# A change to a kernel

A Trainium2 kernel in raw Bass. Each change is traced through the code before it is run; then its result is given, and at the end why.

## The inputs

From the reference program:

~~~python
kernel_name = 'mk_flamingo_gated_d2_seqx_r4_41f237'
~~~

The reference program's inputs, by name, type and shape:

~~~text
x: float32 [2, 1024, 256]
ctx_1024: float32 [2, 77, 256]
fside_BxSxS2_0: float32 [2, 1024, 77]
g_xattn: float32 [2]
g_ffn: float32 [2]
L0_xattn_w_q: float32 [256, 256]
L0_xattn_w_k: float32 [256, 256]
L0_xattn_w_v: float32 [256, 256]
L0_xattn_w_o: float32 [256, 256]
L0_ffn_w1: float32 [1024, 256]
L0_ffn_w2: float32 [256, 1024]
L1_xattn_Wq: float32 [256, 256]
L1_xattn_bq: float32 [256]
L1_xattn_Wk: float32 [256, 256]
L1_xattn_bk: float32 [256]
L1_xattn_Wv: float32 [256, 256]
L1_xattn_bv: float32 [256]
L1_xattn_Wo: float32 [256, 256]
L1_xattn_bo: float32 [256]
L1_xattn_distance_scaling: float32 []
L1_ffn_router_w: float32 [8, 256]
L1_ffn_router_b: float32 [8]
L1_ffn_w1: float32 [8, 256, 1024]
L1_ffn_b1: float32 [8, 1024]
L1_ffn_w2: float32 [8, 1024, 256]
L1_ffn_b2: float32 [8, 256]
L1_ffn_gamma: float32 [256]
L1_ffn_beta: float32 [256]
~~~

## The kernel

This version passes the check below. Parts that the changes do not touch are left out, as marked.

~~~python
import numpy as np
from contextlib import ExitStack
import concourse.bass as bass
from concourse import mybir
F32, F16 = mybir.dt.float32, mybir.dt.float16
ALU = mybir.AluOpType
ACT = mybir.ActivationFunctionType
AX = mybir.AxisListType
B, S, D, H, KEYS, HID = 2, 1024, 256, 16, 77, 1024
HD = D // H
N = B * S
NT = N // 128
UR = 256
NU = N // UR
# ... lines 15 to 48 left out
def build(nc, io):
    es = ExitStack()
    with es:
# ... lines 52 to 109 left out
        qb = sb("qb", [128, NQ, GH, DK, UR], F16)
        vo = sb("vo", [KR, B, 2, TPH, SLOTS, VW], F16)
        vlo = sb("vlo", [KR, B, 2, TPH, SLOTS, HD], F16)
        wsum = sb("wsum", [128, 2]); ws = sb("ws", [128, 2]); wrs = sb("wrs", [128, 2, 2])
        xTf = sb("xTf", [128, NU, DK, UR])
        xTs = xTf[:, :, :, :].rearrange("p u c r -> p (u c r)").bitcast(F16).rearrange(
            "p (u a c r) -> p u a c r", u=NU, a=2, c=DK)
        q = [sb(f"q_{p}", [128, 2, DK, UR], F16) for p in ("hi", "lo")]
        mx = sb("mx", [128, 2, H + 128]);
        mT = sb("mT", [H, 2, UR], F16)
        p32b = sb("p32", [128, 4 * 2 * UR])
        p32 = p32b[0:KR, :].rearrange("p (n t r) -> p n t r", n=4, t=2)
        pp = [sb(f"pp_{p}", [128, 2 * 2 * TPH * UR], F16) for p in ("hi", "lo")]
        ph, pl = [t[0:KR, :].rearrange("p (a t r) -> p a t r", a=2, t=2 * TPH) for t in pp]
        rec = sb("rec", [128, 2, H])
        o32 = sb("o32", [128, 2, 2, D])
        oTf = sb("oTf", [128, 2, DK, UR])
        oTs = oTf[:, :, :, :].rearrange("p u c r -> p (u c r)").bitcast(F16).rearrange(
            "p (u a c r) -> p u a c r", u=2, a=2, c=DK)
        xn = sb("xn", [128, 2, 2, D]); xnk = tw_raw[:, :, :].rearrange("p a (t d) -> p (a t) d", d=D)
        st = sb("st", [128, 4, 2, 6]); mv = sb("mv", [128, 4, 2, 2]); lns = sb("lns", [128, 4, 8, 2])
        am = sb("am", [128, 3, 2]); dq1 = sb("dq1", [128, NT])
        h32, hq1 = [space[:, i * 2 * HID:(i + 1) * 2 * HID].rearrange("p (j n) -> p j n", j=2) for i in (0, 1)]
        hq = [hq1, p32b[:, :].rearrange("p (j n) -> p j n", j=2)]
        ham = sb("ham", [128, 3, 2]); dq2 = sb("dq2", [128, NT])
        hqT = wspace[:, 1].rearrange("p a b c -> p (a b c)").bitcast(F16).rearrange("p (a j c r) -> p a j c r", a=2, j=2, c=FK)
        eh32 = h32[:, :, :].rearrange("p a (b c r) -> p (a b) c r", b=2, c=2)
        ehT = [t[:, 0:2 * FK * UR].rearrange("p (a c r) -> p a c r", a=2, c=FK) for t in pp]
        y32, xgb = [hq1[:, i, :].rearrange("p (a j d) -> p a j d", a=2, j=2) for i in (0, 1)]
        def psum(name, banks):
            return es.enter_context(nc.psum_tensor(name, [128, banks, 512], F32))
        psD2, psBE, psA = psum("psD", 2), psum("psBE", 2), psum("psA", 4)
        psD = [psD2[:, i, :] for i in range(2)]
        psQ, psV, psX = psA[:, 0, :], psA[:, 1:3, :], psA[:, 3, :]
        psG = psA[:, 2, :]
        def spread(w):
            return w[:, :, :].rearrange("p k (c g r) -> p (k c) r g", c=DK, g=GH)
        def spreaded(w):
            return w[:, :, :].rearrange("p k (c r g) -> p (k c) r g", c=DK, g=GH)
# ... lines 149 to 155 stand in the diff
            return {1: psG, 3: psA[:, 1, :], 5: psA[:, 1, :]}.get(u, psX)
        def itb(l, u):
            return psX if l == 0 and u >= NU - 4 else psQ
        def acc_(u):
            return psA[:, 2 - u % 2, :]
        def eps_(n):
            return (psD2[:, 0, :], psD2[:, 1, :], psBE[:, 0, :], psBE[:, 1, :])[n % 4]
        d_x = [sem(f"d_x{u}") for u in range(NU)]
        d_ctx = sem("d_ctx"); d_row = sem("d_row"); d_col = sem("d_col")
        d_w = {k: sem(f"d_w{k[1]}{k[0]}") for k in wraw}
        d_tw1 = sem("d_tw1"); d_tw2 = sem("d_tw2"); d_ew1 = sem("d_ew1"); d_ew2 = sem("d_ew2")
        d_dist = sem("d_dist")
        d_out = [sem(f"d_out{i}") for i in (0, 1)]
        s_const = sem("s_const")
        s_gate = sem("s_gate"); s_gsc = sem("s_gsc")
        s_abs = sem("s_abs"); s_wsp = sem("s_wsp"); s_ws = sem("s_ws"); s_tw = sem("s_tw");
        s_spl = sem("s_spl"); s_wkp = sem("s_wkp"); s_wqp = sem("s_wqp")
        s_sph = sem("s_sph")
        s_kp = sem("s_kp"); s_km = sem("s_km"); s_k32 = sem("s_k32"); s_v32 = sem("s_v32"); s_vp = sem("s_vp"); s_v = sem("s_v")
        s_vop = sem("s_vop"); s_vo = sem("s_vo"); s_kt = sem("s_kt")
        d_ktb = sem("d_ktb"); d_bb = sem("d_bb"); d_q = [sem(f"d_q{i}") for i in range(NQ)]
        s_ln = sem("s_ln"); s_bt = sem("s_bt"); s_bm = sem("s_bm"); s_bias = sem("s_bias")
        c_dve = sem("c_dve"); c_pool = sem("c_pool")
        n_dve, n_pool = [0], [0]
        s_var = sem("s_var"); s_rs = sem("s_rs")
        class Stage:
            def __init__(self, tag, names):
                self.s = {n: sem(f"{n}_{tag}") for n in names.split()}
            def __getitem__(self, n):
                return self.s[n]
        A = [Stage(f"a{l}", "pq pm pmT psc ppv poT pwo pxT qhi qlo mx mTc exp phi plo norm oTh oTl res fac app xn dq q1 xTh xTl")
             for l in (0, 1)]
        F = Stage("f0", "pm1 phT pm2 pxT gelu amax q1 hTc res xn xb xTh")
        E = Stage("f1", "half pm1 pm2 relu hlo y fac xgb xb out")
        L0 = Stage("l0", "fac xn pxT xT")
        C_ONES, C_ID, C_KTB, C_SEL, C_VM, C_ID16, C_IDM = range(1, 8)
        def ge(eng, s, n):
            if n > 0:
                eng.wait_ge(s, n)
# ... lines 195 to 432 left out
        def _(act):
# ... lines 434 to 444 left out
            def tables_v(l):
                act.wait_ge(s_vp, l + 1)
                ge(act, s_v, l)
                a_(v32[:, :, :], psA[0:KEYS, 1 - l, :].rearrange("p (b d) -> p b d", b=B), ACT.Copy,
                   scale=SV).then_inc(s_v32, 1)
            def xT_hi(stage, u, bank=psX):
                act.wait_ge(stage["pxT"], u + 1)
                a_(xTs[:, u, 0, :, :], bank[:, :].rearrange("p (c r) -> p c r", c=DK), ACT.Copy).then_inc(stage["xTh"], 1)
# ... lines 453 to 554 left out
                    i = a_(xn[:, u % 2, j, :], xn[:, u % 2, j, :], ACT.Identity, scale=am[:, 2, j:j + 1],
                           bias=epsc[:, 4:5])
                i.then_inc(a["q1"], 1)
            def shifts(l, u):
                a = A[l]
                act.wait_ge(a["pmT"], u + 1)
                ge(act, a["psc"], 5 * (u - 1))
                a_(mT[:, u % 2, :], psBE[0:H, 0, 0:UR], ACT.Identity, scale=1.0 / SM,
                   bias=epsc[0:H, 6:7]).then_inc(a["mTc"], 1)
            def exponent(l, u, r):
                a, n = A[l], 5 * u + r
                if 0 <= u < NU:
                    act.wait_ge(a["psc"], n + 1)
                    ge(act, a["plo"], n - 3)
                    a_(p32[:, n % 4, :, :], psD[n % 2][0:KR, :].rearrange("p (t r) -> p t r", t=2),
                       ACT.Exp, scale=1.0 / SSC).then_inc(a["exp"], 1)
            def high(l, u, r):
                a, n = A[l], 5 * u + r
                if 0 <= u < NU:
                    act.wait_ge(a["exp"], n + 1)
                    ge(act, a["ppv"], 2 * (u - 1))
                    a_(ph[:, u % 2, 2 * r:2 * r + 2, :], p32[:, n % 4, :, :], ACT.Copy).then_inc(a["phi"], 1)
            def attn_slot(l, s):
                a = A[l]
                for r in range(6):
                    if l == 0:
                        setup(s, r)
                    if l == 1 and s in (3, 4) and r in (1, 4):
                        expert_weights(s, r)
                    u, k = (s - 2, r + 3) if r < 2 else (s - 1, r - 2)
                    if r < 5:
                        exponent(l, u, k)
                        high(l, *((u, k - 1) if k > 0 else (u - 1, 4)))
                    if r == 1 and 0 <= s - 5 < NU:
                        if l == 0:
                            u = s - 5
                            act.wait_ge(a["pxT"], u + 1)
                            a_(xTs[:, u, 0, :, :],
                               itb(l, u)[:, 0:256].bitcast(F16).rearrange("p (c r) -> p c r", c=DK),
# ... lines 594 to 605 stand in the diff
                        queries_hi(l, s + 1)
                    if l == 0 and r == 4 and s == NU - 1:
# ... lines 608 to 616 stand in the diff
                if l == 0 and 0 <= s - 4 < NU:
                    rounded(s - 4)
                if l == 0 and s == NU + 1:
                    ternary_transposed(0, (0,))
                if l == 0 and s > NU + 1:
                    ternary_transposed(s - NU - 1)
                if s < NU:
                    shifts(l, s)
            def ternary_hidden(u, halves=(0, 1)):
                f = F
                if u < NU:
                    for j in halves:
                        n = 2 * u + j
                        act.wait_ge(f["pm1"], n + 1)
                        act.wait_ge(A[0]["dq"], u + 1)
                        if n == 0:
                            act.wait_ge(s_bias, 2)
                        if u > 0:
                            act.wait_ge(f["amax"], u)
                            act.wait_ge(f["q1"], 2 * u)
                        a_(h32[:, j, :], hps(n), ACT.Gelu, scale=dq1[:, n:n + 1]).then_inc(f["gelu"], 1)
            def ternary_rounded(u):
                f = F
                for j in (0, 1):
                    n = 2 * u + j
                    act.wait_ge(f["amax"], u + 1)
                    ge(act, f["phT"], n - 3)
                    a_(hq[u % 2][:, j, :], h32[:, j, :], ACT.Identity, scale=ham[:, 2, j:j + 1],
                       bias=epsc[:, 4:5]).then_inc(f["q1"], 1)
            def ternary_transposed(u, halves=(0, 1)):
                f = F
                if 0 <= u < NU:
                    for j in halves:
                        act.wait_ge(f["phT"], 2 * u + j + 1)
                        ge(act, f["pm2"], u - 1)
                        a_(hqT[:, u % 2, j, :, :], hTps(j), ACT.Identity, bias=epsc[:, 5:6]).then_inc(f["hTc"], 1)
            def ternary_first(s):
                ternary_hidden(s)
# ... lines 655 to 661 stand in the diff
                    act.wait_ge(f["pxT"], u + 1)
                    a_(xTf[:, u, :, :].rearrange("p c r -> p (c r)"), psX[:, :], ACT.Copy).then_inc(f["xTh"], 1)
            def ternary_slot(s):
                ternary_first(s)
                ternary_second(s)
            def expert_hidden(u, steps=range(4)):
                e = E
                if u == 0:
                    act.wait_ge(s_spl, 5)
                act.wait_ge(A[1]["ppv"], min(2 * (NU - 1 + u), 2 * NU))
                ge(act, e["pm2"], u - 1)
                for r in steps:
                    n = 4 * u + r
                    act.wait_ge(e["pm1"], n + 1)
                    ge(act, e["hlo"], n - 3)
                    for i2 in (0, 1):
                        c = 2 * r + i2
                        i = a_(ehT[0][:, u % 2, c, :], eps_(n)[:, i2 * UR:(i2 + 1) * UR], ACT.Relu,
                               scale=1.0 / SW, bias=b1s[:, c:c + 1])
                        i = a_(eh32[:, n % 4, i2, :], eps_(n)[:, i2 * UR:(i2 + 1) * UR], ACT.Relu,
                               scale=1.0 / SW, bias=b1s[:, c:c + 1])
                    i.then_inc(e["relu"], 1)
            queries_hi(0, 0)
            ln0_transposed(1)
            tables_v(0)
            for s in range(NU + 1):
                attn_slot(0, s)
                if s < 3:
                    ln0_transposed(2 * s + 2)
                if s == 2:
                    ln0_applied(7)
            for s in range(1, 5):
                attn_slot(0, NU + s)
                ternary_second(s)
            for s in range(5, NU + 1):
                ternary_slot(s)
            queries_hi(1, 0)
            attn_slot(1, 0)
            ternary_slot(NU + 1)
# ... lines 701 to 714 left out
        def _(dve):
# ... lines 716 to 741 left out
            def xT_lo(stage, u, bank=psX):
                dve.wait_ge(stage["xTh"], u + 1)
                v.tensor_tensor(xTs[:, u, 1, :, :], bank[:, :].rearrange("p (c r) -> p c r", c=DK),
                                xTs[:, u, 0, :, :], ALU.subtract).then_inc(stage["xTl"], 1)
            def split_keys(l):
                dve.wait_ge(s_k32, l + 1)
                link(v.tensor_copy(ksp[0][:, :, :], k32[:, :, :]))
                link(v.tensor_tensor(ksp[1][:, :, :], k32[:, :, :], ksp[0][:, :, :], ALU.subtract))
            def keys_masked(l):
                ge(dve, d_ktb, 3 * 16 * l)
                for p in (0, 1):
                    for r in (0, 1):
                        i = v.tensor_scalar(km[:, p, :, r * KEYS:(r + 1) * KEYS],
                                            ksp[p][:, :, :].rearrange("p c (b k) -> p (c b) k", b=B), pmask[:, r:r + 1],
                                            None, ALU.mult)
                i.then_inc(s_km, 1)
# ... lines 758 to 764 left out
            def tables_v(l, step):
                if step == 0:
                    dve.wait_ge(s_v32, l + 1)
                    ge(dve, s_vop, 4 * l)
                    link(v.tensor_copy(vsp[0][:, :, 0:D], v32[:, :, :]))
                    v.tensor_tensor(vsp[1][:, :, 0:D], v32[:, :, :], vsp[0][:, :, 0:D], ALU.subtract).then_inc(s_v, 1)
                    return
                b, hf = divmod(step - 1, 2)
                dve.wait_ge(s_vop, 4 * l + step)
                for p in (0, 1):
                    src = (psG, psX)[l][0:KR, p * 240:(p + 1) * 240].rearrange("p (t s d) -> p t s d", t=TPH, s=SLOTS)
                    i = v.tensor_tensor((vo, vlo)[p][:, b, hf, :, :, 0:HD], src,
                                        vm[:, :, :].unsqueeze(3).to_broadcast([KR, TPH, SLOTS, HD]), ALU.mult)
                i.then_inc(s_vo, 1 + l)
                if l == 0:
                    v.tensor_scalar(vo[:, b, hf, :, :, HD], vm[:, :, :], SM * SONE, None, ALU.mult).then_inc(s_vo, 1)
# ... lines 781 to 799 left out
            split_keys(0)
            for i in range(2):
                keys_high(0, i)
            keys_masked(0)
# ... lines 804 to 884 left out
                v.scalar_tensor_tensor(x_u, psX[:, :].rearrange("p (j d) -> p j d", j=2), gsc[:, l:l + 1], x_u,
                                       ALU.mult, ALU.add).then_inc(a["res"], 1)
            def residual_stats(l, u, ln):
                dve.wait_ge(A[l]["res"], u + 1)
                stats(ln + u, xs[:, 2 * u:2 * u + 2, :])
            def queries_lo(l, u):
                a = A[l]
                dve.wait_ge(a["qhi"], u + 1)
                if l == 0:
                    i = v.scalar_tensor_tensor(q[1][:, u % 2, :, :].rearrange("p c r -> p (c r)"), psQ[:, :], SW,
                                               q[0][:, u % 2, :, :].rearrange("p c r -> p (c r)"), ALU.mult, ALU.subtract)
                for c in range(DK):
                    if l == 1:
                        i = v.scalar_tensor_tensor(q[1][:, u % 2, c, :], psQ[:, c * UR:(c + 1) * UR], bqs[:, c:c + 1],
                                                   q[0][:, u % 2, c, :], ALU.add, ALU.subtract)
                i.then_inc(a["qlo"], 1)
            def divide(l, u):
                a = A[l]
                dve.wait_ge(a["ppv"], 2 * u + 2)
                ge(dve, a["poT"], u - 1)
                banks = psV[:, :, 0:H * VW].rearrange("p j (h c) -> p j h c", c=VW)
                link(v.reciprocal(rec[:, :, :], banks[:, :, :, HD]))
                v.tensor_tensor(o32[:, u % 2, :, :].rearrange("p j (h d) -> p j h d", h=H), banks[:, :, :, 0:HD],
                                rec[:, :, :].unsqueeze(3).to_broadcast([128, 2, H, HD]), ALU.mult).then_inc(a["norm"], 1)
            def attn_slot(l, s, ln):
                a = A[l]
                for r in range(6):
                    j, k = divmod(r, 3)
                    if s < NU:
                        n = 6 * s + r
                        hn = (6, 6, 4)[k]
                        dve.wait_ge(a["pm"], n + 1)
                        if r == 0:
                            ge(dve, a["pmT"], s - 1)
                        pairs = mx[:, s % 2, j * H:(j + 1) * H].rearrange("p (e q) -> p q e", e=2)
                        v.tensor_reduce(pairs[:, MP[k][0]:MP[k][1]:MP[k][2], :],
                                        psBE[:, n % 2, 0:hn * KEYS].rearrange("p (q e k) -> p q e k", e=2, k=KEYS),
                                        AX.X, ALU.max).then_inc(a["mx"], 1)
                    if r == 0 and 0 <= s - 3 < NU:
# ... lines 924 to 930 stand in the diff
                    if r == 5 and s + 1 < NU:
                        queries_lo(l, s + 1)
                    u = s - 3
                    if r == 3 and l == 1 and 0 <= u < NU:
                        dve.wait_ge(a["oTh"], u + 1)
                        v.tensor_tensor(oTs[:, u % 2, 1, :, :], psX[:, :].rearrange("p (c r) -> p c r", c=DK),
                                        oTs[:, u % 2, 0, :, :], ALU.subtract).then_inc(a["oTl"], 1)
                    if r == 4 and l == 0 and 0 <= s - 4 < NU:
                        quantise(l, s - 4)
                    if r in (2, 4) and l == 1 and NU < s < NU + 3:
                        expert_hidden(s - NU - 1, (r - 2, r - 1))
                    if l == 0 and s < 4:
                        ln0_steps(s, r)
                    if l == 0 and s == 3 and r in (0, 2, 5):
                        small_columns(r)
                    if l == 0 and s == 1 and 1 <= r < 5:
                        if r == 1:
                            dve.wait_ge(s_const, C_VM)
                        tables_v(l, r)
                    if l == 0 and s == 4 and r == 0:
                        ternary_scales()
                    later_stages(l, s, r)
                if 0 <= s - 3 < NU:
                    residual(l, s - 3)
                if l == 0 and s == NU + 2:
                    residual_stats(l, s - 3, ln)
                if l == 0 and s == 7:
                    bias_low(0)
            def ternary_first(s):
                f = F
                u = s
                if u < NU:
                    g = ham
                    for j in (0, 1):
                        n = 2 * u + j
                        dve.wait_ge(f["gelu"], n + 1)
                        i = v.tensor_reduce(g[:, 0, j:j + 1], h32[:, j, :], AX.X, ALU.max, apply_absolute_value=True)
                    link(i)
                    for j in (0, 1):
                        i = v.tensor_scalar(g[:, 1, j:j + 1], g[:, 0, j:j + 1], EPS, 1.0 / 127.0, ALU.max, ALU.mult)
                    link(i)
                    ge(dve, f["q1"], 2 * u)
                    v.reciprocal(g[:, 2, :], g[:, 1, :]).then_inc(f["amax"], 1)
                    for j in (0, 1):
                        n = 2 * u + j
                        v.tensor_scalar(dq2[:, n:n + 1], g[:, 1, j:j + 1], ws[:, 1:2], gate[:, 2:3], ALU.mult, ALU.mult)
                if 5 <= s < 9:
                    if s == 5:
                        dve.wait_ge(A[0]["ppv"], 2 * NU)
                    tables_v(1, s - 4)
            def ternary_second(s):
                f = F
                u = s - 2
                if 0 <= u < NU:
                    x_u = xs[:, 2 * u:2 * u + 2, :]
                    dve.wait_ge(f["pm2"], u + 1)
                    for j in (0, 1):
                        n = 2 * u + j
                        i = v.scalar_tensor_tensor(x_u[:, j, :], psG[:, j * D:(j + 1) * D], dq2[:, n:n + 1],
                                                   x_u[:, j, :], ALU.mult, ALU.add)
                    i.then_inc(f["res"], 1)
                    dve.wait_ge(f["res"], u + 1)
                    stats(2 * NU + u, x_u)
            def ternary_slot(s):
                ternary_first(s)
                ternary_second(s)
# ... lines 997 to 1018 left out
                y = y32[:, u % 2, j, :]
                if j == 0:
                    dve.wait_ge(e["half"], 1)
                    dve.wait_ge(e["xb"], u + 1)
                    dve.wait_ge(d_out[u % 2], 16 * (u // 2))
                else:
                    dve.wait_ge(e["pm2"], u + 1)
                acc = acc_(u)[:, 0:D] if j == 0 else psX[:, D:2 * D]
                link(v.scalar_tensor_tensor(y, xnk[:, 2 * u + j, :], SY / SX, acc, ALU.mult, ALU.add))
                link(v.bn_stats(st[:, n % 4, j, :], y))
                link(v.bn_aggr(mv[:, n % 4, j, :], st[:, n % 4, j, :]))
                v.tensor_scalar(lns[:, n % 4, 0, j:j + 1], mv[:, n % 4, j, 1:2], EPS * SY * SY, None,
                                ALU.add).then_inc(s_var, 1)
            def expert_norm_half(j):
                e, u = E, NU - 1
                n = 4 * NU + u
                y = y32[:, u % 2, j, :]
                dve.wait_ge(e["fac"], u + 1 + j)
                link(v.scalar_tensor_tensor(y, y, mv[:, n % 4, j, 0:1], gg[:, :], ALU.subtract, ALU.mult))
                dve.wait_ge(e["xgb"], u + 1)
                v.scalar_tensor_tensor(y, y, lns[:, n % 4, 5, j:j + 1], xgb[:, u % 2, j, :],
                                       ALU.mult, ALU.add).then_inc(e["out"], 1)
            def expert_norm(u):
                e = E
                n = 4 * NU + u
                y = y32[:, u % 2, :, :]
                dve.wait_ge(e["fac"], u + 1)
                for j in (0, 1):
                    i = v.scalar_tensor_tensor(y[:, j, :], y[:, j, :], mv[:, n % 4, j, 0:1], gg[:, :], ALU.subtract, ALU.mult)
                link(i)
                dve.wait_ge(e["xgb"], u + 1)
                for j in (0, 1):
                    i = v.scalar_tensor_tensor(y[:, j, :], y[:, j, :], lns[:, n % 4, 5, j:j + 1], xgb[:, u % 2, j, :],
                                               ALU.mult, ALU.add)
                i.then_inc(e["out"], 1)
            queries_lo(0, 0)
            for s in range(NU + 1):
                attn_slot(0, s, NU)
                if s == 0:
# ... lines 1058 to 1072 stand in the diff
            attn_slot(1, 0, 3 * NU)
            ternary_slot(NU + 1)
            keys_high(1, 2)
            attn_slot(1, 1, 3 * NU)
            ternary_slot(NU + 2)
            keys_high(1, 3)
            attn_slot(1, 2, 3 * NU)
            ternary_slot(NU + 3)
            for s in range(3, NU + 1):
                attn_slot(1, s, 3 * NU)
            attn_slot(1, NU + 1, 3 * NU)
            attn_slot(1, NU + 2, 3 * NU)
            attn_slot(1, NU + 3, 3 * NU)
            expert_sum(0)
            expert_hidden(2, (0, 1))
            expert_norm(0)
            expert_hidden(2, (2, 3))
            expert_sum(1)
            attn_slot(1, NU + 4, 3 * NU)
            for u in range(3, NU):
                if u > 3:
                    expert_sum(u - 2)
                expert_hidden(u, (0, 1))
                expert_norm(u - 2)
                expert_hidden(u, (2, 3))
            expert_sum(NU - 2)
            expert_sum_half(0)
            expert_norm(NU - 2)
            expert_sum_half(1)
            for j in (0, 1):
                expert_norm_half(j)
        @block.tensor
        def _(pe):
            mm, tr = nc.tensor.matmul, nc.tensor.transpose
            def block(g, n, t):
                return (g * DK * B + n) * KW - g * KS + (t - g) * KR
            def x_transposes(src, done, bank=psX):
                for j in (0, 1):
                    for c in range(DK):
                        i = tr(bank[:, c * UR + j * 128:c * UR + j * 128 + 128], src[:, j, c * 128:(c + 1) * 128], id32[:, :])
                i.then_inc(done, 1)
            def tables_k(l):
                pe.wait_ge(d_ctx, 16)
                pe.wait_ge(s_wkp, l + 1)
                if l == 1:
                    pe.wait_ge(A[0]["qlo"], NU)
                    pe.wait_ge(A[0]["xTh"], NU - 5)
# ... lines 1120 to 1124 left out
            def tables_v(l):
                pe.wait_ge(d_w[l, "v"], 16)
                if l == 1:
                    pe.wait_ge(d_col, 16 * 4)
                    pe.wait_ge(A[0]["xTh"], NU - 4)
                    pe.wait_ge(s_k32, 2)
                for b in range(B):
                    o = psA[0:KEYS, 1 - l, b * D:(b + 1) * D]
                    for k in range(DK):
                        i = mm(o, ctxT[:, k, b * KEYS:(b + 1) * KEYS], wraw[l, "v"][:, k, :],
                               start=(b == 0 and k == 0), stop=(b == 1 and k == DK - 1 and l == 0))
                    if l == 1:
                        i = mm(o, ones32[0:1, 0:KEYS], bv_r[:, :], start=False, stop=(b == 1))
                i.then_inc(s_vp, 1)
            def tables_vo(l, k):
# ... lines 1140 to 1144 left out
                if l == 1:
                    pe.wait_ge(A[0]["xTh"], NU)
                    pe.wait_ge(F["xTh"], k + 1)
# ... lines 1148 to 1163 left out
            def scores(l, u, r):
# ... lines 1165 to 1167 left out
                if r == 0:
                    pe.wait_ge(d_q[u % NQ], QN[l] * (u // NQ + 1) + l * QN[0] * len(range(u % NQ, NU, NQ)))
                    if u == 0:
                        if l == 1:
                            pe.wait_ge(F["gelu"], 2 * NU)
# ... lines 1173 to 1190 left out
            def maxima(l, u, r):
# ... lines 1192 to 1205 left out
                if l == 1:
                    mm(psBE[:, n % 2, 0:hn * KEYS], idm[:, :],
                       bN[:, 2 * u + j:2 * u + j + 1, :].to_broadcast([128, hn, KEYS]), start=True, stop=False)
                    first = False
                for hf, c0, c1, o0 in (((0, 0, 6, 0),), ((1, 4, 6, 0), (0, 6, 8, 2), (1, 6, 8, 4)), ((1, 0, 4, 0),))[k]:
                    i = mm(psBE[:, n % 2, o0 * KEYS:(o0 + c1 - c0) * KEYS], q[0][:, u % 2, hf, j * 128:(j + 1) * 128],
# ... lines 1212 to 1260 left out
            def queries(l, u):
# ... lines 1262 to 1264 left out
                ge(pe, a["xTh"], u - 5)
# ... lines 1266 to 1274 left out
            def input_transposed(l, u):
                a = A[l]
                if not 0 <= u < NU:
                    return
                if itb(l, u) is psX:
                    pe.wait_ge(a["res"], min(u + 2, NU))
                else:
                    pe.wait_ge(a["qhi"], min(u + 6, NU))
                    pe.wait_ge(a["qlo"], min(u + 6, NU))
                pe.wait_ge(a["q1"] if l == 0 else a["xn"], u + 1)
                if l == 0 and u == NU - 5:
                    pe.wait_ge(s_k32, 2)
                ge(pe, a["xTh"], u)
                if l == 1:
                    ge(pe, a["xTl"], u)
                if l == 0:
                    for j in (0, 1):
                        for c in range(DK):
                            i = tr(itb(l, u)[:, (c * UR + j * 128) // 2:(c * UR + j * 128) // 2 + 64].bitcast(F16),
                                   low16(xn[:, u % 2, j, c * 128:(c + 1) * 128]), id16[:, :])
                    i.then_inc(a["pxT"], 1)
                else:
                    x_transposes(xnk[:, 2 * u:2 * u + 2, :], a["pxT"], itb(l, u))
            def outputs_transposed(l, u):
                a = A[l]
                if not 0 <= u < NU:
                    return
                if u == 0:
                    pe.wait_ge((L0["xT"], F["xTh"])[l], NU)
                pe.wait_ge(a["norm"], u + 1)
                ge(pe, a["res"], u)
                if l == 0 and u >= NU - 2:
                    pe.wait_ge(a["xTh"], u - 1)
                ge(pe, a["oTh"], u)
                if l == 1:
                    ge(pe, a["oTl"], u)
                for j in (0, 1):
                    for c in range(DK):
                        i = tr(psX[:, c * UR + j * 128:c * UR + j * 128 + 128],
                               o32[:, u % 2, j, c * 128:(c + 1) * 128], id32[:, :])
                i.then_inc(a["poT"], 1)
            def shifts_transposed(l, u):
                a = A[l]
                pe.wait_ge(a["mx"], 6 * (u + 1))
                ge(pe, a["mTc"], u)
                for j in (0, 1):
                    i = tr(psBE[:, 0, j * 128:(j + 1) * 128], mx[:, u % 2, j * H:j * H + 128], id32[:, :])
                i.then_inc(a["pmT"], 1)
            def attn_slot(l, s):
                a = A[l]
                for r in range(6):
                    if s < NU:
                        maxima(l, s, r)
                    if r < 2:
# ... lines 1329 to 1335 stand in the diff
                    if r == (1 if l == 0 and s == 1 else 3) and s + 1 < NU:
                        before(l, s + 1)
                        queries(l, s + 1)
                    if l == 0 and r == 3 and s == NU - 1:
# ... lines 1340 to 1348 stand in the diff
                    if r in (2, 4) and l == 1 and NU < s < NU + 3:
                        expert_hidden(s - NU - 1, (r - 2, r - 1))
                    if l == 0 and s == 1 and 1 <= r < 5:
                        tables_vo(l, r - 1)
                    if l == 0 and (s, r) in ((1, 3), (2, 3), (3, 0)):
                        ln0_transposes(2 * s + 1)
                    if l == 0 and s == 4 and r == 0:
                        pe.wait_ge(s_abs, 2)
                        pe.wait_ge(A[0]["qhi"], 5)
                        pe.wait_ge(A[0]["qlo"], 5)
                        mm(psQ[:, 0:2], ones32[:, :], wsum[:, :], start=True, stop=True).then_inc(s_wsp, 1)
                    if r == 4 and 0 <= s - 3 < NU:
# ... lines 1361 to 1374 stand in the diff
                pe.wait_ge((L0["xT"], F["xTh"])[l], u + 1)
                if u == 0:
                    if l == 0:
                        pe.wait_ge(s_wqp, 1)
                        pe.wait_ge(s_k32, 1)
                    if l == 1:
                        pe.wait_ge(s_spl, 1)
                        pe.wait_ge(s_wqp, 2)
                    if l == 1:
                        pe.wait_ge(s_const, C_IDM)
                        pe.wait_ge(s_bias, 2)
                        pe.wait_ge(F["hTc"], 2 * NU)
                        pe.wait_ge(F["gelu"], 2 * NU)
            def ternary_hidden(u, halves=(0, 1)):
                f = F
                if u < NU:
                    for j in halves:
                        n = 2 * u + j
                        pe.wait_ge(A[0]["xTh"], u + 1)
# ... lines 1394 to 1402 stand in the diff
                                       tw1[:, k, c * 512:(c + 1) * 512], start=(k == 0), stop=(k == DK - 1))
                        i.then_inc(f["pm1"], 1)
            def ternary_transposed(u, halves=(0, 1)):
                f = F
                if 0 <= u < NU:
                    for j in halves:
                        n = 2 * u + j
                        if n == 0:
                            pe.wait_ge(s_v32, 2)
                        if n == 1:
                            pe.wait_ge(A[0]["norm"], NU)
                        pe.wait_ge(f["q1"], n + 1)
                        ge(pe, f["hTc"], 2 * u - 1 + j)
                        for c in range(FK):
                            i = tr(hTps(j)[:, c, :], low16(hq[u % 2][:, j, c * 128:(c + 1) * 128]), id16[:, :])
                        i.then_inc(f["phT"], 1)
            def ternary_first(s):
                ternary_hidden(s)
                if 5 <= s < 9:
                    tables_vo(1, s - 5)
                ternary_transposed(s - 1)
            def ternary_second(s):
                f = F
                u = s - 2
                if 0 <= u < NU:
                    if u == 0:
                        pe.wait_ge(s_tw, 8)
                    pe.wait_ge(f["hTc"], 2 * u + 2)
                    ge(pe, f["res"], u)
                    for j in (0, 1):
                        for c in range(FK):
                            i = mm(psG[:, j * D:(j + 1) * D], hqT[:, u % 2, j, c, :], tw2[:, c, :],
                                   start=(j == 0 and c == 0), stop=(j == 1 and c == FK - 1))
                    i.then_inc(f["pm2"], 1)
# ... lines 1437 to 1442 stand in the diff
                    x_transposes(xn[:, u % 2, :, :], f["pxT"], psX)
            def ternary_slot(s):
                ternary_first(s)
                ternary_second(s)
            def expert_hidden(u, steps=range(4)):
                e = E
                if u == 0:
                    pe.wait_ge(s_spl, 5)
                    pe.wait_ge(A[1]["mTc"], NU)
                pe.wait_ge(A[1]["xTl"], u + 1)
                xh, xl = parts(u)
                for r in steps:
                    n = 4 * u + r
                    ge(pe, e["relu"], n - 3)
                    if n < 2:
                        pe.wait_ge(A[1]["exp"], 5 * NU)
                    for i2 in (0, 1):
                        c = slice((2 * r + i2) * 128, (2 * r + i2 + 1) * 128)
                        for k in range(DK):
                            for x_, w_ in ((xh, 0), (xl, 0), (xh, 1)):
                                i = mm(eps_(n)[:, i2 * UR:(i2 + 1) * UR], ew1[w_][:, k, c], x_[:, k, :],
                                       start=(i2 == 0 and k == 0 and x_ is xh and w_ == 0),
                                       stop=(i2 == 1 and k == DK - 1 and w_ == 1))
                    i.then_inc(e["pm1"], 1)
            def expert_out(u):
                e = E
                if u == 0:
                    pe.wait_ge(A[1]["norm"], NU)
                pe.wait_ge(e["hlo"], 4 * u + 4)
                ge(pe, e["y"], u - 1)
                last = u == NU - 1
                for j in (0, 1):
                    o = (psX if last and j == 1 else acc_(u))[:, j * D:(j + 1) * D]
                    for c in range(FK):
                        for x_, w_ in ((0, 0), (0, 1), (1, 0)):
                            i = mm(o, ehT[x_][:, u % 2, c, j * 128:(j + 1) * 128], ew2[w_][:, c, :],
                                   start=((last or j == 0) and c == 0 and x_ == 0 and w_ == 0),
                                   stop=((last or j == 1) and c == FK - 1 and x_ == 1))
# ... lines 1481 to 1486 left out
            tables_v(0)
            for s in range(NU + 1):
                attn_slot(0, s)
            for s in range(1, 5):
                attn_slot(0, NU + s)
                ternary_second(s)
# ... lines 1493 to 1546 left out
~~~

## The check

Each version is built for the chip and then run in the instruction-level simulator with its race detector on. The run must end, and the outputs must be finite and agree with the reference within bounds. A version can fail by a data race, a semaphore race, a deadlock, NaN or inf, wrong values, a read of memory that it has not written, or a refusal by the build. The simulator fills memory that was never written with NaN and refuses most reads of bytes that still belong to an earlier tile.

## Change 1, to the kernel above

~~~diff
--- before.py
+++ after.py
@@ -149,7 +149,7 @@
         def low16(t):
             return t.bitcast(F16).rearrange("p (n two) -> p n two", two=2)[:, :, 0]
         def hps(n):
-            return (psD2 if n > 0 and n % 2 == 0 else psBE)[:, :, :].rearrange("p b c -> p (b c)")
+            return (psBE, psD2)[n % 2][:, :, :].rearrange("p b c -> p (b c)")
         def hTps(j):
             return psA[:, j, :][:, :].bitcast(F16)[:, 0:FK * 128].rearrange("p (c r) -> p c r", c=FK)
         def lnb(u):
@@ -594,12 +594,14 @@
                                ACT.Identity, bias=epsc[:, 5:6]).then_inc(a["xTh"], 1)
                         else:
                             xT_hi(a, s - 5, itb(l, s - 5))
-                    if l == 0 and (s, r) == (NU + 1, 1):
-                        ternary_hidden(0, (1,))
+                    if l == 0 and (s, r) == (NU + 1, 2):
+                        ternary_hidden(0, (0,))
                     if l == 0 and (s, r) == (NU + 2, 1):
                         ternary_transposed(0, (1,))
                     if r == 2 and 0 <= s - 3 < NU:
                         outputs_hi(l, s - 3)
+                    if l == 0 and (s, r) == (NU + 1, 2):
+                        ternary_hidden(0, (1,))
                     if r == 3 and 0 <= s - 4 < NU:
                         normalised(l, s - 4)
                     if r == 4 and s + 1 < NU:
@@ -608,9 +610,9 @@
                         tables_k(1)
                     if l == 0 and r == 4 and s == NU:
                         tables_v(1)
-                        ternary_hidden(0, (0,))
                     if r == 4 and l == 0 and s > NU:
-                        ternary_rounded(s - NU - 1)
+                        if s < NU + 3:
+                            ternary_rounded(s - NU - 1)
                         ternary_hidden(s - NU)
                     if r in (2, 4) and l == 1 and NU < s < NU + 3:
                         expert_hidden(s - NU - 1, (r - 2, r - 1))
@@ -655,7 +657,7 @@
                 ternary_transposed(s - 1)
             def ternary_second(s):
                 f = F
-                if 4 <= s < NU:
+                if 2 <= s < NU:
                     ternary_rounded(s)
                 u = s - 4
                 if 0 <= u < NU:
@@ -924,7 +926,7 @@
                         divide(l, s - 3)
                     if r == (1 if s < NU else 0) and 0 <= s - 4 < (NU - 1, NU)[l]:
                         residual_stats(l, s - 4, ln)
-                    if l == 0 and r == 2 and s > NU:
+                    if l == 0 and r == 2 and NU < s < NU + 3:
                         ternary_first(s - NU - 1)
                     if r == 1 and l == 1 and 0 <= s - 5 < NU:
                         xT_lo(a, s - 5, itb(l, s - 5))
@@ -1058,15 +1060,16 @@
                     tables_v(0, 0)
             for s in range(1, 5):
                 attn_slot(0, NU + s, NU)
+                if s > 1:
+                    ternary_first(s)
+                ternary_second(s)
+                if s == 3:
+                    split_keys(1)
                 if s == 4:
-                    ternary_first(4)
-                ternary_second(s)
-            split_keys(1)
-            tables_v(1, 0)
+                    keys_masked(1)
+                    tables_v(1, 0)
             for s in range(5, NU + 1):
                 ternary_slot(s)
-                if s == 5:
-                    keys_masked(1)
                 if s in (6, 7):
                     keys_high(1, s - 6)
             queries_lo(1, 0)
@@ -1329,7 +1332,7 @@
                         scores(l, s - 2, r + 3)
                     elif r < 5:
                         scores(l, s - 1, r - 2)
-                    if r == 0:
+                    if r == 0 and (l == 1 or s != NU + 1):
                         input_transposed(l, s - 5)
                     if r == 2:
                         outputs_transposed(l, s - 3)
@@ -1340,9 +1343,10 @@
                         tables_k(1)
                     if l == 0 and r == 3 and s == NU:
                         tables_v(1)
-                    if l == 0 and (s, r) in ((NU, 3), (NU + 1, 0)):
-                        ternary_hidden(0, (s - NU,))
-                    if r == 3 and l == 0 and s > NU:
+                    if l == 0 and (s, r) == (NU + 1, 1):
+                        ternary_hidden(0, (1,))
+                        input_transposed(0, s - 5)
+                    if r == 3 and l == 0 and s > NU + 1:
                         ternary_hidden(s - NU)
                     if l == 0 and (s, r) == (NU + 2, 1):
                         ternary_transposed(0, (1,))
@@ -1361,14 +1365,17 @@
                         if s == 3 and l == 0:
                             pe.wait_ge(d_w[0, "o"], 16)
                         project(l, s - 3)
-                if l == 0 and s == NU + 1:
-                    ternary_transposed(0, (0,))
                 if l == 0 and s > NU + 1:
                     ternary_transposed(s - NU - 1)
                 values(l, s - 2, 0)
                 if s < NU:
                     shifts_transposed(l, s)
                 values(l, s - 2, 1)
+                if l == 0 and s == NU:
+                    ternary_hidden(0, (0,))
+                if l == 0 and s == NU + 1:
+                    ternary_hidden(1)
+                    ternary_transposed(0, (0,))
                 if l == 0 and s < 3:
                     ln0_transposes(2 * s + 2)
             def before(l, u):
@@ -1394,9 +1401,9 @@
                         if n == 0:
                             pe.wait_ge(s_tw, 4)
                             pe.wait_ge(A[0]["mTc"], NU)
-                        if n == 2:
+                        if n == 1:
                             pe.wait_ge(A[0]["exp"], 5 * NU)
-                        ge(pe, f["gelu"], n - 1 if n > 1 else n)
+                        ge(pe, f["gelu"], n - 1)
                         for c in (0, 1):
                             for k in range(DK):
                                 i = mm(hps(n)[:, c * 512:(c + 1) * 512], xTs[:, u, 0, k, j * 128:(j + 1) * 128],
@@ -1437,6 +1444,8 @@
                 u = s - 4
                 if 0 <= u < NU:
                     pe.wait_ge(f["xn"], u + 1)
+                    if u == 0:
+                        pe.wait_ge(A[0]["xTh"], NU)
                     if 1 <= u < 5:
                         pe.wait_ge(s_vo, 8 + 2 * (u - 1) + 1)
                     ge(pe, f["xTh"], u)
~~~

### Trace

1. Hunks in order, with `NU = 8`:
- `hps(n)`: even n now sits in psBE and odd n in psD2. Before, n=0 and all odd n used psBE.
- ACT attention slot: gelu(0) and gelu(1) move to slot 9, r=2, either side of `outputs_hi`. The hidden(0,(0,)) call at slot 8 goes.
- ACT r=4: `ternary_rounded` runs in slots 9 and 10 only.
- ACT `ternary_second`: rounding starts at s=2 instead of 4.
- DVE: `ternary_first` runs inside slots 9 and 10 only.
- DVE main loop: `ternary_first(2..4)` follows slots 10 to 12; `split_keys(1)` follows slot 11; `keys_masked(1)` follows slot 12, ahead of `tables_v(1, 0)`.
- PE r=0: `input_transposed` is skipped in slot 9.
- PE slot 9, r=1: hidden(0,(1,)), then `input_transposed(0, 4)`. The r=3 hidden starts at slot 10.
- PE slot end: hidden(0,(0,)) after slot 8's values; hidden(1) and transposed(0,(0,)) after slot 9's values.
- PE hidden: the exp wait moves to n=1; the gelu wait becomes n-1.
- PE `ternary_second`: u=0 adds a wait on `xTh` ≥ 8.

2. Coverage of u on each engine. PE hidden: u=0 at end of slot 8 and slot 9 r=1, u=1 at end of slot 9, u=2,3,4 at r=3 of slots 10, 11, 12, then 5 to 7 in `ternary_slot`. ACT hidden: u=0 at slot 9 r=2; `ternary_hidden(s - NU)` gives 1 to 4 in slots 9 to 12. ACT rounding: 0 and 1 in slots 9 and 10, then 2, 3, 4 in `ternary_second(2..4)`. DVE first: 0 and 1 inside slots, 2 to 4 after slots. Each u occurs once and in rising order, so semaphore counts keep their meaning.

3. Is psBE free for n=0 at the end of slot 8? `shifts_transposed(0, 7)` has already waited `a["mx"], 6 * (u + 1)` = 48 on PE, so all maxima are reduced. `pe.wait_ge(A[0]["mTc"], NU)` covers ACT's read of bank 0. Both banks are free.

4. Is psD2 free for n=1? Scores use psD, and the last exponent is number 39. The new `if n == 1: pe.wait_ge(A[0]["exp"], 5 * NU)` waits for 40. `scores(0, 7, 4)` is issued on PE at slot 9 r=1 ahead of the hidden call, and ACT runs exponent(7,4) at slot 9 r=1 before its `pxT` wait. The wait can be met, and the old tenant is gone.

5. Reuse of the two pairs: n overwrites n-2, whose reader is gelu n-2, giving count n-1. `ge(pe, f["gelu"], n - 1)` is exact: n=2 waits 1, n=3 waits 2, n=8 waits 7, n=15 waits 14. Layer 1 takes the banks after `F["gelu"], 2 * NU`. Nothing is one short.

6. Can slot 9 deadlock through the delayed `input_transposed(0, 4)`? ACT r=1 waits `pxT` ≥ 5. PE reaches it after hidden(0,(1,)), which needs exp 40 (already issued by ACT) and xTh ≥ 1. `input_transposed` needs res ≥ 6 (DVE residual(5), end of slot 8), q1 ≥ 5 (ACT rounded(4), end of slot 8) and xTh ≥ 4 (slot 8 r=1). All precede. It writes psX, last read by residual(5), which res 6 covers. The next psX writer, `outputs_transposed(0, 6)`, waits `a["xTh"], u - 1` = 5, so it follows ACT's read. This link holds.

7. ACT slot 9, r=2: gelu(0) needs pm1 1 from slot 8's end; outputs_hi(6) needs PE's r=2 transposes, which need norm 7 from DVE's r=0 divide; gelu(1) needs pm1 2 from PE's r=1. DVE at r=2 waits gelu 1 and 2, after its divide. PE needs none of the later DVE work for these. At r=4 ACT rounds u=0 after amax 1, then waits pm1 3 and 4. PE makes those at slot end, after project(6) and values(7). Those use oTh (ACT r=2) and probabilities whose last `high(7,4)` is also at ACT r=2, ahead of the gelu. The waits inside `values` and `project` are left out. On the printed lines there is no cycle.

8. transposed(0,(0,)) on PE now follows hidden(1). hidden(1) waits gelu 1 and 2 and xTh ≥ 2, and ACT q1 1 comes before ACT's hidden(1) wait. `hTps(0)` is psA bank 0, guarded by `pe.wait_ge(s_v32, 2)`. Half 1 is bank 1, guarded in slot 10 by norm ≥ 8. The crossing between the two engines closes.

9. h32 has a single buffer. ACT gelu of u=1 waits amax ≥ 1 and q1 ≥ 2; u=2 waits amax ≥ 2 and q1 ≥ 4. Rounding u=2 in `ternary_second(2)` waits amax ≥ 3, given by DVE `ternary_first(2)` after slot 10, whose gelu 5 and 6 come from ACT slot 10 r=4, fed by PE slot 10 r=3. u=3 repeats this one slot later. ham[:, 2] is rewritten only after `ge(dve, f["q1"], 2 * u)`: 4 for u=2, met in slot 10. Safe on values and on progress.

10. hq buffers: hq[1] is p32b, still used by attention 0. Its first write, rounded(1), follows amax 2, so gelu 3 and 4, so PE hidden(1), which now sits behind PE's `values(l, s - 2, 1)` for u=7. That is later than before. hq[0] for u=2 waits phT ≥ 1 and 2, matching its two halves; hq[1] for u=3 waits 3 and 4. Covered.

11. DVE dq2: the Trainium skill warns that a Vector read of a just-written per-partition scalar can be stale without a semaphore. `ternary_first(2)` writes columns 4 and 5; the following `ternary_second(2)` reads columns 0 and 1, written in slot 9 with many linked operations between. The columns differ, so no stale read arises from the new adjacency.

12. Keys: `split_keys(1)` waits `s_k32` 2, which comes from slot 7's tables. `keys_masked(1)` keeps its wait of 48 on d_ktb before rewriting km, and its ksp input was linked a slot earlier. The DMA side and the allocations of ksp and km are left out, so nothing can be rested on them.

13. psX before the F transposes: input_transposed(7) fills psX in slot 12, and ACT's read at r=1 gives xTh 8. The new `pe.wait_ge(A[0]["xTh"], NU)` puts the overwrite after it. ACT has issued that copy before `ternary_second(4)`, so it cannot hang. F's write into xTf[:, 0] also falls after PE's hidden(0) reads of xTs.

14. Weighing: no fault was found in the printed lines. The riskiest new access is PE's n=1 hidden write into psD2 while attention scores drain; the exp wait of 40 closes it. The residual risk lies in the unseen waits of `values`, `project` and the pool engine. The forecast is a pass.

Verdict before the run: it passes the check (chance of passing: 85 in 100).

### Result

The version passed the check.

## Why change 1 passed

A near version failed with a data race:

~~~text
PsumBankConflict: PSUM bank conflict (core 0): PE WRITE(psA) and the earlier Activation READ(psA) both use PSUM bank 7, partitions 0-31, and nothing orders them: the earlier instruction is Activation instruction #207 and engine PE is only synchronized with Activation instructions through #206.
Prior Instruction I-1671 : ACT Activation wait:S[pxT_a0]>=8 out=[dt.float16@xTf_set+7168:[[8192, 128], [1, 512]]] in=[dt.float16@psA_set+3072:[[4096, 128], [1, 512]], dt.float32@epsc_set+5:[[7, 128], [1, 1]], 1, 0] func=ActivationFunctionType.Identity  update:S[xTh_a0]++1
[cut]
~~~

From that version to this one:

~~~diff
--- before.py
+++ after.py
@@ -1445,4 +1445,6 @@
                 if 0 <= u < NU:
                     pe.wait_ge(f["xn"], u + 1)
+                    if u == 0:
+                        pe.wait_ge(A[0]["xTh"], NU)
                     if 1 <= u < 5:
                         pe.wait_ge(s_vo, 8 + 2 * (u - 1) + 1)
~~~

The tightest place is `psX` at the first F transposes. In slot 12 ACT copies `input_transposed(7)` out of `psX` at r=1, raising `xTh` to 8; PE then overwrites that bank in `ternary_second(4)`.

In the earlier passing kernel a `q1` wait ordered the two. ACT ran `ternary_rounded(3)` at r=4 of slot 12, after the copy, and PE's `ternary_transposed(3)` waits `f["q1"], n + 1`, that is 7 and 8, before `ternary_second(4)`. This change moves that rounding into ACT's `ternary_second(3)`, ahead of slot 12. The `q1` wait then no longer reaches the copy. PE's `hTc` ≥ 6 and gelu ≥ 8 (n=9) are met by slot 11.

The new `pe.wait_ge(A[0]["xTh"], NU)` for u=0 restores the order. Without it, the near version failed on this copy: Activation instruction #207, I-1671, waits `pxT_a0` ≥ 8 and reads `psA_set+3072` (the fourth bank of psA), while PE is synchronized only through #206. The PE instruction is cut; it is likely the first F transpose.

The deciding rule is the message's: accesses of two engines to one bank and partitions must be ordered. The Trainium skill's PSUM page states it for the chip too, as semaphore-guarding by bank × quadrant. A chip was not run.

The trace in hindsight. The forecast was right. Step 13 decided it: "The new `pe.wait_ge(A[0]["xTh"], NU)` puts the overwrite after it" is the line the near version lacked. Step 13 does not say why the line became necessary, namely that `q1` 7 and 8 had carried the order until `ternary_rounded(3)` moved before slot 12. Step 14 ranked the n=1 write into psD2 as riskiest; the `exp` wait of 40 does cover it, but the near version's failure shows `psX` was the exposed place. Steps 7 and 10 lean on `values`, whose waits are left out, and step 12 leaves the DMA side and allocations open; the pass settles those doubts for the simulator only.

To carry over. When an instruction that raises a semaphore moves earlier on its engine, list which earlier instructions on that engine other engines were ordered after only through that wait. Here the moved rounding had also guarded an unrelated `psX` read.
